# A change to a kernel

A Trainium2 kernel in raw Bass. Each change is traced through the code before it is run; then its result is given, and at the end why.

## The kernel

This version passes the check below.

~~~python
from contextlib import ExitStack
import concourse.bass as bass
from concourse import mybir
F32 = mybir.dt.float32
F32R = mybir.dt.float32r
I16 = mybir.dt.int16
I32 = mybir.dt.int32
U32 = mybir.dt.uint32
ALU = mybir.AluOpType
ACT = mybir.ActivationFunctionType
P = 128
HOT = (0, 2, 4, 6, 7, 8, 9, 11, 12, 14, 19)
FULL, SHORT = 104, 13
APART = 7
def diagonal_at(row, chunk, n):
    if row < FULL:
        return APART * row + 1 + chunk
    i = row - FULL
    return (n + 1) * i + (APART, APART + SHORT * (n + 1), 2 * APART)[chunk]
def cold_fields(F):
    return [f for f in range(F) if f not in HOT]
def dlrm_tower(nc, ids, hot_ids, dense, hot_tables, tables, w1_in, w2_in, vec_in, scratch, out):
    B, F = ids.shape
    D = dense.shape[0]
    N = F + 1
    T = B // P
    COLD = cold_fields(F)
    S = len(HOT)
    TC = [-(-tables[f].shape[0] // P) for f in HOT]
    TCX = max(TC)
    H1, H2 = w1_in.shape[2], w2_in.shape[2]
    O1, O2 = H1 // P, H2 // P
    Q = 4
    G = P // Q
    NQ = N * Q
    R = FULL + SHORT
    assert D == P and T == 4 and N == 27 and H1 == B and O2 == 2
    groups = [COLD[i:i + 4] for i in range(0, len(COLD), 4)]
    NG = len(groups)
    K0 = [sum(TC[:s]) for s in range(S + 1)]
    TABLES = 7
    RING = 14
    RINGS = 3
    GANGS = 4
    SPAN = G // GANGS
    REPACKS = 4
    BEHIND = {1: 0, 2: 1, 4: 2, 5: 3, 6: 4, 7: 5, 9: 6, 10: 7}
    EARLY = 2 * NG
    assert sorted(BEHIND.values()) == list(range(EARLY))
    PARTS = 1
    IDS_FIRST = (1, 4, S)
    AHEAD = 2
    with ExitStack() as ctx:
        def sb(name, shape, dt):
            return ctx.enter_context(nc.sbuf_tensor(name, shape, dt))
        def ps(name, shape, dt):
            return ctx.enter_context(nc.psum_tensor(name, shape, dt))
        def sem(name):
            return ctx.enter_context(nc.semaphore(name))
        ids_i = sb("ids_i", [P, T, F], I32)
        ids_bc = sb("ids_bc", [P, S, B], I16)
        ident = sb("ident", [P, P], F32)
        row_of = {tc: sb(f"row_of{tc}", [P, tc], F32) for tc in sorted(set(TC))}
        row_of_i = {tc: sb(f"row_of_i{tc}", [P, tc], I32) for tc in sorted(set(TC))}
        dense_t = sb("dense_t", [P, B], F32)
        rows = sb("rows", [P, RINGS, len(COLD), D], F32)
        table = sb("table", [P, TABLES, TCX, D], F32)
        table_hi = sb("table_hi", [P, 2, TCX, D], F32R)
        table_lo = sb("table_lo", [P, 2, TCX, D], F32R)
        one_hot = sb("one_hot", [P, RING, B], F32R)
        vecs_t = sb("vecs_t", [P, T, G, N, Q], F32)
        gram_s = sb("gram_s", [P, 2, N, G], F32)
        pairs = sb("pairs", [R, 2, Q, 3 * G], F32)
        w1 = sb("w1", [P, 5, H1], F32)
        w2 = sb("w2", [P, O1, H2], F32)
        vec = sb("vec", [P, O1 + 2 * O2], F32)
        h1 = sb("h1", [P, 2, O1, P], F32)
        square = h1[:, 0].rearrange("p o b -> p (o b)")
        h2 = sb("h2", [P, 2, O2, P], F32)
        y = sb("y", [1, P, T], F32)
        turned = [ps(f"turned{i}", [P, 4, P], F32) for i in range(2)]
        gram = [ps(f"gram{i}", [P, 4 * P], F32) for i in range(GANGS)]
        acc = [ps(f"acc{i}", [P, B], F32) for i in range(2)]
        ids_landed = sem("ids_landed")
        hot_ids_landed = [sem(f"hot_ids_landed{i}") for i in range(len(IDS_FIRST))]
        table_landed = [sem(f"table_landed{s}") for s in range(S)]
        dense_landed = sem("dense_landed")
        w1_landed = sem("w1_landed")
        rest_landed = sem("rest_landed")
        group_landed = [[sem(f"group_landed{t}_{j}") for j in range(NG)] for t in range(T)]
        ident_zero = sem("ident_zero")
        ident_ready = sem("ident_ready")
        iota_ready = sem("iota_ready")
        rows_ready = sem("rows_ready")
        hi_ready = sem("hi_ready")
        lo_ready = sem("lo_ready")
        hot_dve = sem("hot_dve")
        hot_square = sem("hot_square")
        hot_act = sem("hot_act")
        hot_used = sem("hot_used")
        hot_kept = sem("hot_kept")
        dense_kept = sem("dense_kept")
        group_turned = sem("group_turned")
        group_kept_act = sem("group_kept_act")
        group_kept_dve = sem("group_kept_dve")
        gram_ready = sem("gram_ready")
        moved_act = sem("moved_act")
        moved_dve = sem("moved_dve")
        written = [sem(f"written{t}") for t in range(T)]
        repacked = [sem(f"repacked{t}") for t in range(T)]
        w1_ready = sem("w1_ready")
        acc_ready = sem("acc_ready")
        acc_kept = sem("acc_kept")
        out_written = sem("out_written")
        def one(t):
            return [("one", t, o) for o in range(O1)]
        def rest(t):
            return [("two", t, 0), ("two", t, 1), ("three", t, 0)]
        def grams(t):
            return [("gram", t, k) for k in range(GANGS)]
        work = grams(0) + [("turn", 2, 0)] + grams(1) + [("turn", 2, 1)] + one(0) + [("turn", 2, 2)] + rest(0)
        work += one(1) + [("turn", 2, 3)] + grams(2) + [("turn", 3, 0)] + rest(1) + [("turn", 3, 1), ("turn", 3, 2), ("turn", 3, 3)]
        work += grams(3) + one(2) + rest(2) + one(3) + rest(3)
        layers = [u for u in work if u[0] in ("one", "two", "three")]
        acc_number = {u: n for n, u in enumerate(layers)}
        def slots(t, first, count):
            return vecs_t[:, t, :, first:first + count, :].rearrange("d g n s -> d n g s")
        def group_bank(t, j):
            n = group_number(t, j)
            return gram[n % 4][:].rearrange("p (k b) -> p k b", k=4) if n < EARLY else turned[n % 2][:]
        def group_number(t, j):
            return NG * t + j
        def gram_bank(g):
            return gram[g % GANGS][:, 0:SPAN * N].rearrange("p (i m) -> p m i", m=N)
        def gram_place(g):
            t, k = divmod(g, GANGS)
            return gram_s[:, t % 2, :, SPAN * k:SPAN * k + SPAN]
        def load_hot_ids(queue, i):
            a, b = (0, *IDS_FIRST)[i:i + 2]
            src = hot_ids[a:b, :].rearrange("(o s) b -> o s b", o=1).to_broadcast([P, b - a, B])
            queue.dma_start(ids_bc[:, a:b, :], src).then_inc(hot_ids_landed[i], 16)
        def write(queue, t, samples):
            queue.wait_ge(moved_act, GANGS // 2 * (t + 1))
            queue.wait_ge(moved_dve, GANGS // 2 * (t + 1))
            for s in samples:
                queue.dma_start(scratch[t, s], gram_s[G * s:G * s + G, t % 2, :, :].rearrange("p m g -> p (m g)")
                                ).then_inc(written[t], 16)
        def every(t, apart, first, count, units):
            flat = scratch[t].rearrange("s n x -> s (n x)")[:, first * G:(first + apart * count) * G]
            return flat.rearrange("s (n x) -> n s x", n=count)[:, :, 0:units * G]
        def repack(queue, t, parts):
            queue.wait_ge(written[t], 16 * Q)
            if t >= 2:
                queue.wait_ge(acc_ready, acc_number["one", t - 2, O1 - 1] + 1)
            for part in parts:
                if part == 0:
                    to = pairs[0:FULL, t % 2, :, :]
                    src = every(t, APART, 1, FULL, 3)
                else:
                    c = part - 1
                    to = pairs[FULL:R, t % 2, :, c * G:c * G + G]
                    src = every(t, N + 1, diagonal_at(FULL, c, N), SHORT, 1)
                queue.dma_start(to, src).then_inc(repacked[t], 16)
        block = ctx.enter_context(nc.Block())
        @block.sync
        def _(sp):
            def load_table(s):
                if s >= TABLES:
                    sp.wait_ge(hot_used, K0[s - TABLES + 1])
                sp.dma_start(table[:, s % TABLES, 0:TC[s], :],
                             hot_tables[:, K0[s]:K0[s + 1], :]).then_inc(table_landed[s], 16)
            sp.dma_start(ids_i[:], ids.rearrange("(p t) f -> p t f", t=T)).then_inc(ids_landed, 16)
            for s in range(S):
                if s >= AHEAD:
                    sp.wait_ge(table_landed[s - AHEAD], 16)
                load_table(s)
                if s == 2:
                    load_hot_ids(sp, 2)
                if s == 3:
                    sp.dma_start(dense_t[:], dense).then_inc(dense_landed, 16)
            sp.dma_start(w1[:], w1_in).then_inc(w1_landed, 16)
            sp.dma_start(w2[:], w2_in).then_inc(rest_landed, 16)
            sp.dma_start(vec[:], vec_in).then_inc(rest_landed, 16)
            for t in range(T):
                write(sp, t, (0, 1))
                repack(sp, t, (0, 1) if t == T - 1 else range(REPACKS))
            sp.wait_ge(acc_kept, len(layers))
            sp.dma_start(out.rearrange("(a b) o -> a (b o)", a=1),
                         y[:].rearrange("a p t -> a (p t)")).then_inc(out_written, 16)
            sp.wait_ge(out_written, 16)
        @block.gpsimd
        def _(pool):
            pool.memset(ident[:], 0.0).then_inc(ident_zero, 1)
            for tc in sorted(row_of):
                pool.iota(row_of_i[tc][:], pattern=[[1, tc]], base=0, channel_multiplier=tc).then_inc(iota_ready, 1)
            pool.wait_ge(ident_zero, 1)
            pool.affine_select(out=ident[:], in_=ident[:], compare_op=ALU.not_equal, fill=1.0, base=0,
                               pattern=[[-1, P]], channel_multiplier=1).then_inc(ident_ready, 1)
            pool.wait_ge(ids_landed, 16)
            for t in range(T):
                for j, group in enumerate(groups):
                    if t >= RINGS:
                        pool.wait_ge(group_turned, group_number(t - RINGS, j) + 1)
                    for f in group:
                        pool.indirect_dma_start(
                            rows[:, t % RINGS, COLD.index(f), :], None, tables[f],
                            bass.IndirectOffsetOnAxis(ap=ids_i[:, t, f:f + 1].bitcast(U32), axis=0),
                        ).then_inc(group_landed[t][j], 16)
        @block.vector
        def _(dve):
            dve.wait_ge(iota_ready, len(row_of))
            for tc in sorted(row_of):
                nc.vector.tensor_copy(row_of[tc][:], row_of_i[tc][:]).then_inc(rows_ready, 1)
            dve.wait_ge(rows_ready, len(row_of))
            def ids_there(s):
                if s in (0, *IDS_FIRST):
                    dve.wait_ge(hot_ids_landed[(0, *IDS_FIRST).index(s)], 16)
            def one_hot_made(s, c):
                k = K0[s] + c
                if k >= RING:
                    dve.wait_ge(hot_used, k - RING + 1)
                nc.vector.tensor_scalar(one_hot[:, k % RING, :], ids_bc[:, s, :], row_of[TC[s]][:, c:c + 1], None,
                                        ALU.is_equal).then_inc(hot_dve, 1)
            def low_part(s, i):
                if i == 0:
                    dve.wait_ge(hi_ready, s + 1)
                    if s >= 2:
                        dve.wait_ge(hot_used, K0[s - 1])
                cs = slice(i * TC[s] // PARTS, (i + 1) * TC[s] // PARTS)
                nc.vector.tensor_tensor(table_lo[:, s % 2, cs, :], table[:, s % TABLES, cs, :],
                                        table_hi[:, s % 2, cs, :], ALU.subtract).then_inc(lo_ready, 1)
            ids_there(0)
            for c in range(4):
                one_hot_made(0, c)
            for i in range(PARTS):
                low_part(0, i)
            for s in range(S):
                if s:
                    ids_there(s)
                first = 0 if s else 4
                for c in range(first, TC[s] - 1):
                    one_hot_made(s, c)
                if s + 1 < S:
                    low_part(s + 1, 0)
            dve.wait_ge(w1_landed, 16)
            nc.vector.tensor_tensor(w1[:, 0, :], w1[:, 0, :], w1[:, 1, :], ALU.add).then_inc(w1_ready, 1)
            def layer_kept(kind, t, o):
                n = acc_number[kind, t, o]
                dve.wait_ge(acc_ready, n + 1)
                if n == 0:
                    dve.wait_ge(rest_landed, 32)
                if kind == "three":
                    last = nc.vector.tensor_copy(y[0:1, :, t].rearrange("a (g s) -> a s g", s=4),
                                                 acc[n % 2][0:1, 0:P].rearrange("a (s g) -> a s g", s=4))
                else:
                    to, bias = (h1, o) if kind == "one" else (h2, O1 + o)
                    last = nc.vector.tensor_scalar(to[:, t % 2, o, :], acc[n % 2][:, 0:P], vec[:, bias:bias + 1], 0.0,
                                                   ALU.add, ALU.max)
                last.then_inc(acc_kept, 1)
            def group_kept(t, j):
                dve.wait_ge(group_turned, group_number(t, j) + 1)
                nc.vector.tensor_copy(slots(t, 1 + S + 4 * j, len(groups[j])),
                                      group_bank(t, j)[:, 0:len(groups[j]), :].rearrange("d n (g s) -> d n g s", s=Q)).then_inc(group_kept_dve, 1)
            def pairs_moved(t, k):
                g = GANGS * t + k
                dve.wait_ge(gram_ready, g + 1)
                if k == 1 and t >= 2:
                    dve.wait_ge(written[t - 2], 16 * Q)
                nc.vector.tensor_copy(gram_place(g), gram_bank(g)).then_inc(moved_dve, 1)
            for kind, t, i in work:
                if kind == "turn":
                    group_kept(t, i)
                elif kind == "gram":
                    if i % 2:
                        pairs_moved(t, i)
                else:
                    layer_kept(kind, t, i)
        @block.scalar
        def _(act):
            load_hot_ids(act, 0)
            load_hot_ids(act, 1)
            def hot_last(s):
                if s == 0:
                    act.wait_ge(rows_ready, len(row_of))
                if s in (0, *IDS_FIRST):
                    act.wait_ge(hot_ids_landed[(0, *IDS_FIRST).index(s)], 16)
                k = K0[s + 1] - 1
                if s:
                    act.wait_ge(hot_act, s)
                nc.scalar.activation(square, ids_bc[:, s, :], ACT.Square, scale=-1.0,
                                     bias=row_of[TC[s]][:, TC[s] - 1:TC[s]]).then_inc(hot_square, 1)
                act.wait_ge(hot_square, s + 1)
                if k >= RING:
                    act.wait_ge(hot_used, k - RING + 1)
                nc.scalar.activation(one_hot[:, k % RING, :], square, ACT.Relu, scale=-1.0,
                                     bias=1.0).then_inc(hot_act, 1)
            def keep_hot(s):
                act.wait_ge(hot_used, K0[s + 1])
                nc.scalar.activation(vecs_t[:, :, :, 1 + s, :].rearrange("d t g s -> d (t g) s"),
                                     turned[s % 2][:].rearrange("d t (g s) -> d (t g) s", s=Q), ACT.Copy).then_inc(hot_kept, 1)
            def group_kept(t, j):
                act.wait_ge(group_turned, group_number(t, j) + 1)
                nc.scalar.activation(slots(t, 1 + S + 4 * j, len(groups[j])),
                                     group_bank(t, j)[:, 0:len(groups[j]), :].rearrange("d n (g s) -> d n g s", s=Q), ACT.Copy).then_inc(group_kept_act, 1)
            def high_part(s):
                act.wait_ge(table_landed[s], 16)
                if s >= 2:
                    act.wait_ge(hot_used, K0[s - 1])
                nc.scalar.activation(table_hi[:, s % 2, 0:TC[s], :], table[:, s % TABLES, 0:TC[s], :],
                                     ACT.Copy).then_inc(hi_ready, 1)
            hot_last(0)
            high_part(0)
            high_part(1)
            hot_last(1)
            for s in range(S):
                keep_hot(s)
                if s + 2 < S:
                    high_part(s + 2)
                    hot_last(s + 2)
                if s == 2:
                    act.wait_ge(dense_landed, 16)
                    for t in range(T):
                        last = nc.scalar.activation(vecs_t[:, t, :, 0, :],
                                                    dense_t[:, t * P:t * P + P].rearrange("d (s g) -> d g s", s=Q), ACT.Copy)
                    last.then_inc(dense_kept, 1)
                if s in BEHIND:
                    group_kept(*divmod(BEHIND[s], NG))
            def pairs_moved(t, k):
                g = GANGS * t + k
                act.wait_ge(gram_ready, g + 1)
                if k == 0 and t >= 2:
                    act.wait_ge(written[t - 2], 16 * Q)
                nc.scalar.activation(gram_place(g), gram_bank(g), ACT.Copy).then_inc(moved_act, 1)
            for kind, t, i in work:
                if kind == "gram":
                    if i % 2 == 0:
                        pairs_moved(t, i)
                    if i == GANGS - 1:
                        write(act, t, (2, 3))
                        if t == T - 1:
                            repack(act, t, (2, 3))
        @block.tensor
        def _(pe):
            def turn(t, j):
                n = group_number(t, j)
                if 4 <= n < EARLY:
                    pe.wait_ge(group_kept_act, n - 3)
                if n >= EARLY:
                    if n < EARLY + 2:
                        pe.wait_ge(hot_kept, S)
                    else:
                        pe.wait_ge(group_kept_dve, n - EARLY - 1)
                pe.wait_ge(group_landed[t][j], 16 * len(groups[j]))
                for i, f in enumerate(groups[j]):
                    last = nc.tensor.transpose(group_bank(t, j)[:, i, :], rows[:, t % RINGS, COLD.index(f), :], ident[:])
                last.then_inc(group_turned, 1)
            def hot(s):
                if s >= 2:
                    pe.wait_ge(hot_kept, s - 1)
                pe.wait_ge(hi_ready, s + 1)
                for c in range(TC[s]):
                    if c < TC[s] - 1:
                        pe.wait_ge(hot_dve, K0[s] - s + c + 1)
                    else:
                        pe.wait_ge(hot_act, s + 1)
                    picked = one_hot[:, (K0[s] + c) % RING, :]
                    nc.tensor.matmul(turned[s % 2][:].rearrange("d k b -> d (k b)"),
                                     table_hi[:, s % 2, c, :], picked, start=(c == 0), stop=False)
                    pe.wait_ge(lo_ready, PARTS * s + c * PARTS // TC[s] + 1)
                    nc.tensor.matmul(turned[s % 2][:].rearrange("d k b -> d (k b)"), table_lo[:, s % 2, c, :], picked,
                                     start=False, stop=(c == TC[s] - 1)).then_inc(hot_used, 1)
            def gram_products(t, k):
                g = GANGS * t + k
                if k == 0:
                    if t == 0:
                        pe.wait_ge(hot_kept, S)
                        pe.wait_ge(dense_kept, 1)
                        pe.wait_ge(group_kept_act, EARLY)
                    if t >= 1:
                        pe.wait_ge(group_kept_dve, NG * (t + 1) - EARLY)
                if t:
                    pe.wait_ge(moved_dve if k % 2 else moved_act, GANGS // 2 * (t - 1) + k // 2 + 1)
                for i in range(SPAN):
                    for s in range(Q):
                        one = vecs_t[:, t, SPAN * k + i, :, s]
                        last = nc.tensor.matmul(gram[k][G * s:G * s + N, i * N:i * N + N], one, one,
                                                start=True, stop=True)
                last.then_inc(gram_ready, 1)
            def layer(kind, t, o):
                n = acc_number[kind, t, o]
                oc = slice(o * P, o * P + P)
                if n >= 2:
                    pe.wait_ge(acc_kept, n - 1)
                if kind == "one":
                    if n == 0:
                        pe.wait_ge(w1_ready, 1)
                    nc.tensor.matmul(acc[n % 2][:, 0:P], w1[:, 0, oc], dense_t[:, t * P:t * P + P],
                                     start=True, stop=False)
                    if o == 0:
                        pe.wait_ge(repacked[t], 16 * REPACKS)
                    for c in range(3):
                        last = nc.tensor.matmul(acc[n % 2][:, 0:P], w1[0:R, 2 + c, oc],
                                                pairs[:, t % 2, :, c * G:c * G + G],
                                                start=False, stop=(c == 2))
                elif kind == "two":
                    if (t, o) == (0, 0):
                        pe.wait_ge(rest_landed, 32)
                    for c in range(O1):
                        if o == 0:
                            pe.wait_ge(acc_kept, acc_number["one", t, c] + 1)
                        last = nc.tensor.matmul(acc[n % 2][:, 0:P], w2[:, c, oc], h1[:, t % 2, c, :],
                                                start=(c == 0), stop=(c == O1 - 1))
                else:
                    for c in range(O2):
                        pe.wait_ge(acc_kept, acc_number["two", t, c] + 1)
                        last = nc.tensor.matmul(acc[n % 2][0:1, 0:P], vec[:, O1 + O2 + c:O1 + O2 + c + 1],
                                                h2[:, t % 2, c, :], start=(c == 0), stop=(c == O2 - 1))
                last.then_inc(acc_ready, 1)
            pe.wait_ge(ident_ready, 1)
            for s in range(S):
                hot(s)
                if s in BEHIND:
                    turn(*divmod(BEHIND[s], NG))
            for kind, t, i in work:
                if kind == "turn":
                    turn(t, i)
                elif kind == "gram":
                    gram_products(t, i)
                elif kind in ("one", "two", "three"):
                    layer(kind, t, i)
def kernel(**inputs):
    import numpy as _np
    import concourse.bacc as _bacc
    from concourse import mybir as _mybir
    from concourse.bass_utils import run_bass_kernel_spmd as _run
    given = {name: _np.ascontiguousarray(value) for name, value in inputs.items()}
    ids = given["ids"]
    batch, fields = ids.shape
    n, tiles = fields + 1, batch // P
    dense = given["r_dense_features"]
    width = dense.shape[1]
    cold = cold_fields(fields)
    tables = [given[f"tbl_{f}"] for f in range(fields)]
    hot_ids = ids[:, list(HOT)].reshape(P, tiles, len(HOT)).transpose(2, 1, 0).reshape(len(HOT), batch)
    dense_t = dense.reshape(P // 4, 4, tiles, width).transpose(3, 2, 1, 0).reshape(width, batch)
    hot = []
    for f in HOT:
        rows, wide = tables[f].shape
        chunks = -(-rows // P)
        padded = _np.zeros((P * chunks, wide), tables[f].dtype)
        padded[:rows] = tables[f]
        hot.append(padded.reshape(P, chunks, wide))
    w_top1 = given["W_top1"]
    hidden = w_top1.shape[1]
    field_of = [0] + [f + 1 for f in HOT] + [f + 1 for f in cold]
    pair_at = {pair: i for i, pair in enumerate((i, j) for i in range(n) for j in range(i + 1, n))}
    w1 = _np.zeros((P, 5, hidden), w_top1.dtype)
    w1[:, 0] = w_top1[:width]
    w1[:, 1] = w_top1[-width:]
    for row in range(FULL + SHORT):
        for c in range(3):
            pair = tuple(sorted(field_of[i] for i in divmod(diagonal_at(row, c, n), n)))
            w1[row, 2 + c] = w_top1[width + pair_at[pair]]
    w2 = given["W_top2"].reshape(hidden // P, P, -1).transpose(1, 0, 2)
    vec = _np.concatenate([given[name].reshape(-1, P).T for name in ("b_top1", "b_top2", "W_top3")], axis=1)
    nc = _bacc.Bacc("TRN2", target_bir_lowering=False, num_devices=1)
    arrays, aps = {}, {}
    sent = {"ids": ids, "hot_ids": hot_ids.astype(_np.int16), "dense": dense_t, "hot": _np.concatenate(hot, axis=1),
            "W_top1": w1, "W_top2": w2, "vec": vec}
    sent.update({f"tbl_{f}": tables[f] for f in cold})
    for name, value in sent.items():
        a = _np.ascontiguousarray(value)
        arrays[f"in_{name}"] = a
        aps[name] = nc.dram_tensor(f"in_{name}", a.shape, _mybir.dt.from_np(a.dtype), kind="ExternalInput").ap()
    scratch = nc.dram_tensor("scratch", (tiles, 4, P // 4, n * P // 4), _mybir.dt.float32, kind="Internal").ap()
    out = nc.dram_tensor("out_y", (batch, 1), _mybir.dt.float32, kind="ExternalOutput").ap()
    dlrm_tower(nc, aps["ids"], aps["hot_ids"], aps["dense"], aps["hot"],
               [aps[f"tbl_{f}"] if f in cold else tables[f] for f in range(fields)],
               aps["W_top1"], aps["W_top2"], aps["vec"], scratch, out)
    r = _run(nc, [arrays], core_ids=[0])
    return r.results[0]["out_y"]
~~~

## The check

Each version is built for the chip and then run in the instruction-level simulator with its race detector on. The run must end, and the outputs must be finite and agree with the reference within bounds. A version can fail by a data race, a semaphore race, a deadlock, NaN or inf, wrong values, a read of memory that it has not written, or a refusal by the build. The simulator fills memory that was never written with NaN and refuses most reads of bytes that still belong to an earlier tile.

## Change 1, to the kernel above

~~~diff
--- before.py
+++ after.py
@@ -19,11 +19,11 @@
     return (n + 1) * i + (APART, APART + SHORT * (n + 1), 2 * APART)[chunk]
 def cold_fields(F):
     return [f for f in range(F) if f not in HOT]
-def dlrm_tower(nc, ids, hot_ids, dense, hot_tables, tables, w1_in, w2_in, vec_in, scratch, out):
-    B, F = ids.shape
+def dlrm_tower(nc, ids, hot_ids, dense, dense_rows, hot_tables, tables, w1_in, w2_in, vec_in, scratch, out):
+    T, F = ids.shape[1:]
+    B = P * T
     D = dense.shape[0]
     N = F + 1
-    T = B // P
     COLD = cold_fields(F)
     S = len(HOT)
     TC = [-(-tables[f].shape[0] // P) for f in HOT]
@@ -42,7 +42,10 @@
     RING = 14
     RINGS = 3
     GANGS = 4
-    SPAN = G // GANGS
+    BOTH = 2
+    HALF = P // 2
+    SPAN = G // BOTH // GANGS
+    WIDE = N + 1
     REPACKS = 4
     BEHIND = {1: 0, 2: 1, 4: 2, 5: 3, 6: 4, 7: 5, 9: 6, 10: 7}
     EARLY = 2 * NG
@@ -63,13 +66,14 @@
         row_of = {tc: sb(f"row_of{tc}", [P, tc], F32) for tc in sorted(set(TC))}
         row_of_i = {tc: sb(f"row_of_i{tc}", [P, tc], I32) for tc in sorted(set(TC))}
         dense_t = sb("dense_t", [P, B], F32)
+        dense_v = sb("dense_v", [P, B], F32)
         rows = sb("rows", [P, RINGS, len(COLD), D], F32)
         table = sb("table", [P, TABLES, TCX, D], F32)
         table_hi = sb("table_hi", [P, 2, TCX, D], F32R)
         table_lo = sb("table_lo", [P, 2, TCX, D], F32R)
         one_hot = sb("one_hot", [P, RING, B], F32R)
         vecs_t = sb("vecs_t", [P, T, G, N, Q], F32)
-        gram_s = sb("gram_s", [P, 2, N, G], F32)
+        gram_s = sb("gram_s", [P, 2, BOTH, N, G], F32)
         pairs = sb("pairs", [R, 2, Q, 3 * G], F32)
         w1 = sb("w1", [P, 5, H1], F32)
         w2 = sb("w2", [P, O1, H2], F32)
@@ -77,7 +81,7 @@
         h1 = sb("h1", [P, 2, O1, P], F32)
         square = h1[:, 0].rearrange("p o b -> p (o b)")
         h2 = sb("h2", [P, 2, O2, P], F32)
-        y = sb("y", [1, P, T], F32)
+        y = sb("y", [1, B], F32)
         turned = [ps(f"turned{i}", [P, 4, P], F32) for i in range(2)]
         gram = [ps(f"gram{i}", [P, 4 * P], F32) for i in range(GANGS)]
         acc = [ps(f"acc{i}", [P, B], F32) for i in range(2)]
@@ -131,10 +135,10 @@
         def group_number(t, j):
             return NG * t + j
         def gram_bank(g):
-            return gram[g % GANGS][:, 0:SPAN * N].rearrange("p (i m) -> p m i", m=N)
+            return gram[g % GANGS][:, 0:G // GANGS * BOTH * N].rearrange("p (x q m) -> p q m x", q=BOTH, m=N)
         def gram_place(g):
             t, k = divmod(g, GANGS)
-            return gram_s[:, t % 2, :, SPAN * k:SPAN * k + SPAN]
+            return gram_s[:, t % 2, :, :, G // GANGS * k:G // GANGS * (k + 1)]
         def load_hot_ids(queue, i):
             a, b = (0, *IDS_FIRST)[i:i + 2]
             src = hot_ids[a:b, :].rearrange("(o s) b -> o s b", o=1).to_broadcast([P, b - a, B])
@@ -143,8 +147,9 @@
             queue.wait_ge(moved_act, GANGS // 2 * (t + 1))
             queue.wait_ge(moved_dve, GANGS // 2 * (t + 1))
             for s in samples:
-                queue.dma_start(scratch[t, s], gram_s[G * s:G * s + G, t % 2, :, :].rearrange("p m g -> p (m g)")
-                                ).then_inc(written[t], 16)
+                first = HALF * (s // BOTH) + N * (s % BOTH)
+                queue.dma_start(scratch[t, s], gram_s[first:first + WIDE, t % 2, s % BOTH, :, :].rearrange(
+                    "p m g -> p (m g)")).then_inc(written[t], 16)
         def every(t, apart, first, count, units):
             flat = scratch[t].rearrange("s n x -> s (n x)")[:, first * G:(first + apart * count) * G]
             return flat.rearrange("s (n x) -> n s x", n=count)[:, :, 0:units * G]
@@ -169,7 +174,7 @@
                     sp.wait_ge(hot_used, K0[s - TABLES + 1])
                 sp.dma_start(table[:, s % TABLES, 0:TC[s], :],
                              hot_tables[:, K0[s]:K0[s + 1], :]).then_inc(table_landed[s], 16)
-            sp.dma_start(ids_i[:], ids.rearrange("(p t) f -> p t f", t=T)).then_inc(ids_landed, 16)
+            sp.dma_start(ids_i[:], ids).then_inc(ids_landed, 16)
             for s in range(S):
                 if s >= AHEAD:
                     sp.wait_ge(table_landed[s - AHEAD], 16)
@@ -177,7 +182,8 @@
                 if s == 2:
                     load_hot_ids(sp, 2)
                 if s == 3:
-                    sp.dma_start(dense_t[:], dense).then_inc(dense_landed, 16)
+                    sp.dma_start(dense_v[:], dense_rows).then_inc(dense_landed, 16)
+            sp.dma_start(dense_t[:], dense).then_inc(w1_landed, 16)
             sp.dma_start(w1[:], w1_in).then_inc(w1_landed, 16)
             sp.dma_start(w2[:], w2_in).then_inc(rest_landed, 16)
             sp.dma_start(vec[:], vec_in).then_inc(rest_landed, 16)
@@ -185,8 +191,7 @@
                 write(sp, t, (0, 1))
                 repack(sp, t, (0, 1) if t == T - 1 else range(REPACKS))
             sp.wait_ge(acc_kept, len(layers))
-            sp.dma_start(out.rearrange("(a b) o -> a (b o)", a=1),
-                         y[:].rearrange("a p t -> a (p t)")).then_inc(out_written, 16)
+            sp.dma_start(out.rearrange("(a b) o -> a (b o)", a=1), y[:]).then_inc(out_written, 16)
             sp.wait_ge(out_written, 16)
         @block.gpsimd
         def _(pool):
@@ -242,7 +247,7 @@
                     one_hot_made(s, c)
                 if s + 1 < S:
                     low_part(s + 1, 0)
-            dve.wait_ge(w1_landed, 16)
+            dve.wait_ge(w1_landed, 32)
             nc.vector.tensor_tensor(w1[:, 0, :], w1[:, 0, :], w1[:, 1, :], ALU.add).then_inc(w1_ready, 1)
             def layer_kept(kind, t, o):
                 n = acc_number[kind, t, o]
@@ -250,8 +255,7 @@
                 if n == 0:
                     dve.wait_ge(rest_landed, 32)
                 if kind == "three":
-                    last = nc.vector.tensor_copy(y[0:1, :, t].rearrange("a (g s) -> a s g", s=4),
-                                                 acc[n % 2][0:1, 0:P].rearrange("a (s g) -> a s g", s=4))
+                    last = nc.vector.tensor_copy(y[:, t * P:t * P + P], acc[n % 2][0:1, 0:P])
                 else:
                     to, bias = (h1, o) if kind == "one" else (h2, O1 + o)
                     last = nc.vector.tensor_scalar(to[:, t % 2, o, :], acc[n % 2][:, 0:P], vec[:, bias:bias + 1], 0.0,
@@ -319,10 +323,8 @@
                     hot_last(s + 2)
                 if s == 2:
                     act.wait_ge(dense_landed, 16)
-                    for t in range(T):
-                        last = nc.scalar.activation(vecs_t[:, t, :, 0, :],
-                                                    dense_t[:, t * P:t * P + P].rearrange("d (s g) -> d g s", s=Q), ACT.Copy)
-                    last.then_inc(dense_kept, 1)
+                    nc.scalar.activation(vecs_t[:, :, :, 0, :].rearrange("d t g s -> d (t g) s"),
+                                         dense_v[:].rearrange("d (x s) -> d x s", s=Q), ACT.Copy).then_inc(dense_kept, 1)
                 if s in BEHIND:
                     group_kept(*divmod(BEHIND[s], NG))
             def pairs_moved(t, k):
@@ -382,8 +384,10 @@
                     pe.wait_ge(moved_dve if k % 2 else moved_act, GANGS // 2 * (t - 1) + k // 2 + 1)
                 for i in range(SPAN):
                     for s in range(Q):
-                        one = vecs_t[:, t, SPAN * k + i, :, s]
-                        last = nc.tensor.matmul(gram[k][G * s:G * s + N, i * N:i * N + N], one, one,
+                        first, x = BOTH * (SPAN * k + i), Q // 2 * i + s // 2
+                        two = vecs_t[:, t, first:first + BOTH, :, s].rearrange("d g n -> d (g n)")
+                        row = HALF * (s % 2)
+                        last = nc.tensor.matmul(gram[k][row:row + BOTH * N, x * BOTH * N:(x + 1) * BOTH * N], two, two,
                                                 start=True, stop=True)
                 last.then_inc(gram_ready, 1)
             def layer(kind, t, o):
@@ -441,8 +445,11 @@
     width = dense.shape[1]
     cold = cold_fields(fields)
     tables = [given[f"tbl_{f}"] for f in range(fields)]
-    hot_ids = ids[:, list(HOT)].reshape(P, tiles, len(HOT)).transpose(2, 1, 0).reshape(len(HOT), batch)
-    dense_t = dense.reshape(P // 4, 4, tiles, width).transpose(3, 2, 1, 0).reshape(width, batch)
+    column = [64 * (row % 2) + 32 * (row // 4 % 2) + 2 * (row // 8) + row // 2 % 2 for row in range(P)]
+    ids = ids.reshape(tiles, P, fields)[:, column]
+    hot_ids = ids[:, :, list(HOT)].transpose(2, 0, 1).reshape(len(HOT), batch)
+    ids = ids.transpose(1, 0, 2)
+    dense_rows = dense.reshape(tiles, P, width)[:, column].reshape(batch, width).T
     hot = []
     for f in HOT:
         rows, wide = tables[f].shape
@@ -465,16 +472,17 @@
     vec = _np.concatenate([given[name].reshape(-1, P).T for name in ("b_top1", "b_top2", "W_top3")], axis=1)
     nc = _bacc.Bacc("TRN2", target_bir_lowering=False, num_devices=1)
     arrays, aps = {}, {}
-    sent = {"ids": ids, "hot_ids": hot_ids.astype(_np.int16), "dense": dense_t, "hot": _np.concatenate(hot, axis=1),
+    sent = {"ids": ids, "hot_ids": hot_ids.astype(_np.int16), "dense": dense.T, "dense_rows": dense_rows,
+            "hot": _np.concatenate(hot, axis=1),
             "W_top1": w1, "W_top2": w2, "vec": vec}
     sent.update({f"tbl_{f}": tables[f] for f in cold})
     for name, value in sent.items():
         a = _np.ascontiguousarray(value)
         arrays[f"in_{name}"] = a
         aps[name] = nc.dram_tensor(f"in_{name}", a.shape, _mybir.dt.from_np(a.dtype), kind="ExternalInput").ap()
-    scratch = nc.dram_tensor("scratch", (tiles, 4, P // 4, n * P // 4), _mybir.dt.float32, kind="Internal").ap()
+    scratch = nc.dram_tensor("scratch", (tiles, 4, n + 1, n * P // 4), _mybir.dt.float32, kind="Internal").ap()
     out = nc.dram_tensor("out_y", (batch, 1), _mybir.dt.float32, kind="ExternalOutput").ap()
-    dlrm_tower(nc, aps["ids"], aps["hot_ids"], aps["dense"], aps["hot"],
+    dlrm_tower(nc, aps["ids"], aps["hot_ids"], aps["dense"], aps["dense_rows"], aps["hot"],
                [aps[f"tbl_{f}"] if f in cold else tables[f] for f in range(fields)],
                aps["W_top1"], aps["W_top2"], aps["vec"], scratch, out)
     r = _run(nc, [arrays], core_ids=[0])
~~~

### Trace

1. The hunks, in order.
- Signature and shapes: `dense_rows` is added; `T, F = ids.shape[1:]`, `B = P * T`.
- Constants: `BOTH = 2`, `HALF = 64`, `SPAN = 32 // 2 // 4 = 4`, `WIDE = 28`.
- SBUF: new `dense_v`; `gram_s` becomes `[P, 2, BOTH, N, G]`; `y` becomes `[1, B]`.
- `gram_bank` and `gram_place`: views with a q axis.
- `write`: 28 partitions per sample set, starting at `first`.
- SP: direct ids load, `dense_v` on `dense_landed`, `dense_t` on `w1_landed`, plain `out` store.
- DVE: `w1_landed` waited to 32; plain copy to `y`.
- ACT: one dense copy from `dense_v`.
- PE: gram matmuls of 54 by 54 at partition 0 or 64.
- Host: `column` permutation, two dense layouts, `scratch` with n + 1 rows.

2. Shapes of the inputs. Host ids become (128, 4, 26), so T = 4, F = 26, B = 512 and N = 27; the assertion holds. The direct load matches `ids_i [P, T, F]`. `hot_ids` is ordered (field, t, position), the order of a one-hot column. Both views use the same permuted positions.

3. Space. `dense_v` adds 2048 bytes and `gram_s` adds 6912 bytes per partition. `TCX` depends on table sizes that are not printed, so the total cannot be formed.

4. Dense loads. `dense_v` alone raises `dense_landed`, and ACT waits for 16 before its copy. `dense_t` and `w1` both raise `w1_landed`. DVE waits for 32, the full count of both, and then raises `w1_ready`. PE waits for `w1_ready` before its first read of `dense_t` in a layer. The Trainium skill's DMA page warns that a partial count on a shared semaphore proves nothing; 32 is the full count here. Closed.

5. The dense copy. In `vecs_t[:, :, :, 0, :]` the t step is G*N*Q and the g step is N*Q, so (t g) merges with 128 entries. `dense_v` as (x s) gives x = 32t + g. Both sides are [128, 128, 4]. Closed.

6. Gram operand. `vecs_t[:, t, first:first + 2, :, s]` has steps g = 108 and n = 4. Since 27 * 4 = 108, (g n) merges to 54 elements at step 4. For i = 0, s = 0: first = 8k, x = 0. For i = 1, s = 3: x = 3, row = 64. For i = 3, s = 3: first = 8k + 6, x = 7, columns 378 to 431. The bank holds 512 columns. Output partitions are 0..53 or 64..117, starting on column tiles 0 and 64. Each product has start and stop set, so a later clearing of bits spoils no sum.

7. Does the sample order survive? A position is p = 8(4k + i) + 4q + s. The diagonal block of sample q lies in rows and columns 27q onward of its 54 square. After the move, X = 8k + 2i + s//2. `write` takes index S with half S//2 = s % 2 and q = S % 2, giving batch column 32S + X = 64(s%2) + 32q + 8k + 2i + s//2. `column[p]` is 64(p%2) + 32(p//4%2) + 2(p//8) + p//2%2, the same number. The Gram results are in natural order, agreeing with `dense.T` and the plain `y` copy. Closed.

8. Scratch bounds. One sample row set is 28 * 27 * 32 elements, or 756 units of G. The large repack slices to unit 729. The short ones start at 7, 371 and 14, and the greatest slice end is 371 + 364 = 735, within 756. The last units read are 724 and 371 + 336 = 707, both below 729. Row 27 of scratch, units 729 to 755, is only slice padding and is never fetched.

9. Ordering of the moves. PE raises `gram_ready` on its last matmul of a gang; ACT and DVE wait for g + 1. Reuse of a gram bank waits for `moved_act` or `moved_dve`. A new write to `gram_s[t % 2]` waits for `written[t - 2]` at 64, four DMAs. The second mover is covered by its own wait at k = 1. No open race.

10. Who wrote every byte that the move reads? `gram_bank` takes all 128 partitions and columns 0:432. The new matmuls write partitions 0..53 and 64..117 only. Partitions 54..63 and 118..127 must come from an earlier use of the bank. Earlier uses are transposes through `group_bank` with n < EARLY = 8, in `gram[n % 4]`.

11. The coverage of those transposes. COLD has 26 - 11 = 15 fields, so the groups are of 4, 4, 4 and 3. `gram[0]`, `gram[1]` and `gram[2]` get four transposes, columns 0..511 on all partitions. `gram[3]` serves n = 3 and n = 7, both with j = 3 and three fields, so it gets columns 0..383. Nothing else touches `gram[3]`: `hot` uses `turned`, layers use `acc`. Before the change the move read `SPAN * N = 8 * 27 = 216` columns, inside 384, so the gaps between 27-row blocks held old transposed data.

12. Now the read reaches column 431. In `gram[3]`, columns 384..431 on partitions 54..63 and 118..127 were never written when DVE runs `pairs_moved(0, 3)`. Does a narrower view hide them? `gram[g % GANGS][:, ...]` has no partition limit, and x = 7 covers 378..431. The Trainium skill's PSUM page says a matmul leaves data in inactive partitions untouched even where its quadrant bit is set. The bytes are therefore the simulator's NaN fill.

13. Where they go: `gram_s` partition 54, q = 1, X = 31 receives them, and `write` for s = 1 takes partitions 27..54, so they reach row 27 of `scratch[0, 1]`; likewise partition 118 for s = 3. By step 8 no repack fetches that row, so `out` would stay correct. The read itself remains.

14. Weighing. Index mapping, bounds and semaphores hold. The one fault is certain on every schedule: the first DVE move of `gram[3]` reads PSUM never written. It should be reported as a read of unwritten memory, with a NaN on the way as the close alternative; a pass is possible only if an unused NaN is tolerated.

Verdict before the run: it reads memory that it has not written, or goes out of bounds (chance of passing: 27 in 100).

### Result

The version read memory that it had not written, or went out of bounds.

~~~text
RuntimeError: Attempt to read data for psum tensor gram3 (id: 6) accessed memory that's partially uninitialized
~~~

## Trying a fix

Step 12 found it: `gram3` in the message is `gram[3]`, and "partially uninitialized" fits columns 384 to 431 on partitions 54..63 and 118..127. A repair must give those bytes a value before the matmuls; one early memset keeps the 28-partition writes.

~~~diff
--- before.py
+++ after.py
@@ -214,8 +214,9 @@
         @block.vector
         def _(dve):
+            nc.vector.memset(gram[GANGS - 1][:, 3 * P:4 * P], 0.0).then_inc(rows_ready, 1)
             dve.wait_ge(iota_ready, len(row_of))
             for tc in sorted(row_of):
                 nc.vector.tensor_copy(row_of[tc][:], row_of_i[tc][:]).then_inc(rows_ready, 1)
-            dve.wait_ge(rows_ready, len(row_of))
+            dve.wait_ge(rows_ready, len(row_of) + 1)
             def ids_there(s):
                 if s in (0, *IDS_FIRST):
@@ -286,5 +287,5 @@
             def hot_last(s):
                 if s == 0:
-                    act.wait_ge(rows_ready, len(row_of))
+                    act.wait_ge(rows_ready, len(row_of) + 1)
                 if s in (0, *IDS_FIRST):
                     act.wait_ge(hot_ids_landed[(0, *IDS_FIRST).index(s)], 16)
~~~

The memset covers columns 384 to 511 on all partitions; the transposes of `gram[3]` cover the rest. Both waits on `rows_ready` now count the extra increment, so `hot_dve` and `hot_act` order PE after the memset. Padding row 27 becomes finite and stays unfetched by `repack`. No space is added. A later fault that the stopped run hid is the main risk, though the index and semaphore chains recount cleanly. Chance of passing: 88 in 100.

The patched version passed the check.

The run confirms that the memset lets the version pass; it shows nothing of a chip, where the patched version was not run. The patch gives the refused bytes a value and keeps the whole change; by the code the outputs do not depend on those zeros, so it only quiets the check. ACT's first `hot_last` now also waits for a memset whose bytes it does not use. The try says that a repair must give those bytes a value before the matmuls; that is too strong, since a repair may also leave them unread: `pairs_moved` split to the partitions that the matmuls write, with `write` cut to N partitions (not run).

## Why change 1 failed

The rule comes from the check: a copy's read of PSUM bytes that nothing has written is refused, whether or not their value is used later. Before the change the view was 8 * 27 = 216 columns wide, inside the 384 that three-field groups fill, so old transposed data stood in the gaps. By the code the outputs do not depend on the gap bytes, since no repack fetches row 27.

On a chip. Only the checker objects to this; by the code and the pages no harm to the result on a chip follows (not run).

The trace in hindsight. Steps 10 to 12 decided it, and they hold. Recounted: 3 * 128 = 384, 8 * 54 = 432, and the last repack units are 724 and 707. The result settles the doubt left in step 14: the simulator refuses the read itself, before an unused NaN could matter. The space total that step 3 could not form did not stop the build. In the check the patched version met no second fault behind the first.

To carry over. When a read takes in bytes that its own producers do not write, list who wrote them over the full new range. For a PSUM evacuation of all partitions after matmuls on fewer, do so bank by bank, since a short last group may cover fewer columns than the widened view.
